# A change to a kernel

A Trainium2 kernel in Tile. Each change is traced through the code before it is run; then its result is given, and at the end why.

## The inputs

The reference program's inputs, by name, type and shape:

~~~text
x: float32 [6250, 128]
src: int32 [100000]
dst: int32 [100000]
edge_type_32: int32 [100000]
node_type_16: int32 [6250]
L0_gnn_Wk: float32 [2, 16, 128, 128]
L0_gnn_Wq: float32 [2, 16, 128, 128]
L0_gnn_Wv: float32 [2, 16, 128, 128]
L0_gnn_Wa: float32 [2, 16, 128, 128]
L0_gnn_Watt: float32 [2, 8, 32, 16, 16]
L0_gnn_Wmsg: float32 [2, 8, 32, 16, 16]
L0_gnn_pri: float32 [2, 8, 32]
L0_gnn_skip: float32 [2, 16]
L0_gnn_ln_g: float32 [2, 128]
L0_gnn_ln_b: float32 [2, 128]
L0_gnn_ff_w: float32 [128, 128]
L0_gnn_ff_b: float32 [128]
~~~

## The kernel

This version passes the check below. Parts that the changes do not touch are left out, as marked.

~~~python
from contextlib import ExitStack
import concourse.bass as bass
import concourse.tile as tile
from concourse import mybir
from concourse.bass import ds
from concourse.masks import make_identity
from concourse._compat import with_exitstack
F32 = mybir.dt.float32
BF16 = mybir.dt.bfloat16
I32 = mybir.dt.int32
AF = mybir.ActivationFunctionType
ALU = mybir.AluOpType
AX = mybir.AxisListType
PSUM = bass.MemoryType.PSUM
DRAM = bass.MemoryType.DRAM
P = 128
J = 17
BIG = 1.0e30
LN_EPS = 1e-5
SB = 4
NC = 4
BINS = P // NC
CH = 4
MOST = 8
HOP = 4.0
ASK = 1.0
SLOTS = 50
HELD = 5 + SLOTS // CH
OWN = (25, 21, 19, 18, 17, 16, 15, 14, 13, 12, 11)
# ... lines 30 to 35 stand in the diff
def bins_of_degrees(lam):
    return max(0, int(lam - 3.0 * lam ** 0.5))
def slots_for(own, bins, low):
    return [P * sum(q == 0 or (q < bins - 1 and k >= low + q) for k in own)
            for q in reversed(range(bins))]
def windows_of_types(n, pad, types, width):
    import math
    low, high = [0], [0]
    for t in range(1, types):
        share = t / types
        mean, dev = pad + n * share, math.sqrt(n * share * (1 - share))
        low.append(max(0, int((mean - 5.0 * dev) // P) * P))
        high.append(int(mean + 5.0 * dev) + 1)
    assert n / types + pad + 5.0 * math.sqrt(n / types) <= width
    return low, high
@with_exitstack
def kernel_body(
    ctx: ExitStack,
    tc: tile.TileContext,
    x: bass.AP,
    src: bass.AP,
    dst: bass.AP,
    etype: bass.AP,
    ntype: bass.AP,
    Wk: bass.AP,
    Wq: bass.AP,
    Wv: bass.AP,
    Wa: bass.AP,
    Watt: bass.AP,
    Wmsg: bass.AP,
    pri: bass.AP,
    skip: bass.AP,
    ln_g: bass.AP,
    ln_b: bass.AP,
    ff_w: bass.AP,
    ff_b: bass.AP,
    out: bass.AP,
):
    nc = tc.nc
    N, D = out.shape
    NP = x.shape[0]
    NT = NP // P
    EC = src.shape[1]
    NCH = EC // J
    L, TY, _, _ = Wk.shape
    _, H, RT, HS, _ = Watt.shape
    HP = H // 2
    TG = RT // 16
    TC = TY // NC
    LOW = bins_of_degrees(P * EC / N)
    CB, SHB = len(OWN), len(SHARED)
    KB = OWN * NC + SHARED
    NB = len(KB)
    OWN0, SHARED0 = CB * P, NC * CB * P
    def riders(k, groups):
        out, lanes = [], [P] * k
        at = max(main for main, _, _, _ in groups) + 1
        for main, first, n, rest in groups:
            assert n * rest + first <= P
            lanes[main] = first
            for g in range(n):
                out.append((at, rest, main, first + g * rest))
                lanes[at] = rest
                at += 1
        assert at == k and all(a >= b for a, b in zip(lanes, lanes[1:]))
        return out, lanes
    tails = {c * CB + i: riders(OWN[i], g) for c in range(NC) for i, g in OWN_TAILS.items()}
    tails.update({NC * CB + i: riders(SHARED[i], g) for i, g in SHARED_TAILS.items()})
    holds = slots_for(OWN, BINS, LOW)
    NR = NB * P
    KO = [sum(KB[:b]) for b in range(NB)]
    KS = sum(KB)
    PAD = P * EC + P
    STB0 = 4
    NEAR = 64
    ROOM = 1024
    AHEAD = 14
    PACK = 1 << 11
    assert LOW <= min(KB) and OWN0 < PACK and SHB * P < PACK and NC * BINS == P
    assert EC < ROOM and (N + 1) * ROOM < 1 << 24
    assert D == P and H * HS == D and H == 8 and HS == 16 and EC % J == 0 and NP > N and L == 2
    assert max(KB) * H + P <= 512 and max(KB) <= P and min(KB) >= CH and NR >= NP and NB <= P and TY == NC * TC
    WIN = SB * P
    LO, HI = windows_of_types(N, NP - N, TY, WIN)
    WC = max(HI[t] - LO[t] for t in range(TY)) + WIN
    WB = -(-WC // P)
    keep = ctx.enter_context(tc.tile_pool(name="keep", bufs=1))
    wts = ctx.enter_context(tc.tile_pool(name="wts", bufs=1))
    dram = ctx.enter_context(tc.tile_pool(name="dram", bufs=1, space=DRAM))
# ... lines 125 to 130 stand in the diff
    ident = keep.tile([P, P], F32, name="ident")
    make_identity(nc, ident)
    ell = keep.tile([P, KS], I32, name="ell")
    neg = keep.tile([P, KS], F32, name="neg")
    degr = keep.tile([P, NB], F32, name="degr")
    nonempty = keep.tile([P, NB], F32, name="nonempty")
    start = keep.tile([P, NB], I32, name="start")
    node = keep.tile([P, NB], I32, name="node")
    row2 = keep.tile([P, TG, NB], I32, name="row2")
    alpha = keep.tile([P, L, NB], F32, name="alpha")
    beta = keep.tile([P, L, NB], F32, name="beta")
    over = keep.tile([1, 1], I32, name="over")
    deepest = keep.tile([1, 1], I32, name="deepest")
    wkqv = wts.tile([P, 3, TY, D], F32, name="wkqv")
    wq0 = wts.tile([P, TY, D], F32, name="wq0")
    wa = wts.tile([P, TY, D], F32, name="wa")
    bdk = wts.tile([P, RT, 2 * HS], F32, name="bdk")
    bdv = wts.tile([P, RT, 2 * HS], F32, name="bdv")
    prit = wts.tile([P, RT], F32, name="prit")
    gt = wts.tile([P, L, D], F32, name="gt")
    bt = wts.tile([P, L, D], F32, name="bt")
    ffw = wts.tile([P, D], F32, name="ffw")
    ffb = wts.tile([1, D], F32, name="ffb")
    one_row = wts.tile([1, P], F32, name="one_row")
    def load_typed(to, w):
        nc.scalar.dma_start(to, w.rearrange("t d o -> d t o"))
    def load_edge_weights(l, heads=range(H)):
        if heads[0] == 0:
            nc.vector.memset(bdk, 0.0)
            nc.vector.memset(bdv, 0.0)
        for h in heads:
            s = slice(h * HS, (h + 1) * HS)
            c = slice((h % 2) * HS, (h % 2 + 1) * HS)
            nc.scalar.dma_start(bdk[s, :, c], Watt[l, h].rearrange("t d o -> d t o"))
            (nc.scalar if l else nc.sync).dma_start(bdv[s, :, c],
                                                    Wmsg[l, h].rearrange("t d o -> d t o"))
            (nc.scalar if l else nc.sync).dma_start(prit[s, :],
                                                    pri[l, h:h + 1, :].to_broadcast([HS, RT]))
    def scale_edge_weights():
        nc.vector.tensor_scalar(prit, prit, 1.0 / float(HS) ** 0.5, None, op0=ALU.mult)
        nc.vector.tensor_tensor(bdk, bdk, prit.unsqueeze(2).to_broadcast([P, RT, 2 * HS]),
                                op=ALU.mult)
    def load_later():
        nc.sync.dma_start(wq0, Wq[0].rearrange("t d o -> d t o"))
        nc.sync.dma_start(wa, Wa[0].rearrange("t d o -> d t o"))
        for l in range(L):
# ... lines 177 to 185 left out
    def rows(ap, i0, k):
# ... lines 187 to 199 left out
    def typed_steps(pool, types, ntb, hT, n, outs):
        types = list(types)
        for j, (t, xm) in enumerate(masked(pool, types, ntb, hT, n)):
# ... lines 203 to 212 left out
    def table_block(pool, ps_pool, kT, vT, i, share, bufs, store, w=1):
        for tg in range(TG):
            tt = slice(tg * 16, (tg + 1) * 16)
            st = pool.tile([P, 16, 2 * D], F32, name="st", bufs=bufs)
            for half, (yT, bd) in enumerate(((kT, bdk), (vT, bdv))):
# ... lines 218 to 235 left out
    pp2 = prep.enter_context(tc.tile_pool(name="prep2", bufs=2))
# ... lines 237 to 288 left out
    fetched = [0]
    def fetch(end):
        while fetched[0] < min(end, NT):
            g = fetched[0]
            nc.gpsimd.indirect_dma_start(
                out=ring[:, g % TY, :], out_offset=None, in_=x,
                in_offset=bass.IndirectOffsetOnAxis(ap=inv[:, g:g + 1], axis=0))
            fetched[0] += 1
    with tc.manual_schedule(engines={mybir.EngineType.Pool, mybir.EngineType.DVE,
                                     mybir.EngineType.PE, mybir.EngineType.Activation}):
# ... lines 299 to 388 left out
        for r in range(N * RT, NP * RT, P):
            n = min(P, NP * RT - r)
            nc.sync.dma_start(tabs[1][r:r + n, :], zeros[:n])
        nc.scalar.copy(units[:, 0], ident)
        nc.scalar.activation(units[:, 1], ident, AF.Copy, scale=float(P))
        nc.gpsimd.tensor_scalar(kvi, srci, float(RT), None, op0=ALU.mult)
# ... lines 395 to 398 left out
        fetch(SB)
# ... lines 400 to 419 left out
    def ordered(got, deg):
# ... lines 421 to 432 left out
        got.append((deg, ptr))
# ... lines 434 to 458 left out
    def degrees(got):
# ... lines 460 to 480 left out
        at = pp.tile([P, 2, NEAR], BF16, name="endat")
        nc.vector.tensor_copy(at, parts[:, :2])
# ... lines 483 to 499 left out
        for c0 in range(0, NEAR, G):
            sl = slice(c0, c0 + G)
            ol = pp2.tile([P, G, P], BF16, name="oc")
            nc.vector.tensor_tensor(ol, at[:, 0, sl].unsqueeze(2).to_broadcast([P, G, P]),
# ... lines 504 to 507 left out
            nc.vector.tensor_tensor(eq, at[:, 1, sl].unsqueeze(2).to_broadcast([P, G, NT]),
# ... lines 509 to 526 left out
    unsorted = nc.values_load(nfi[0:1, 0:1], min_val=0, max_val=P * EC)
    cnt = dram.tile([NP + P, 1], I32, name="cnt")
    order = dram.tile([P * EC, 2], I32, name="order")
    with tc.If(unsorted > 0):
        found = []
        for _ in degrees_any(found):
            pass
# ... lines 534 to 536 left out
        nc.sync.dma_start(cnt[:NP, 0].rearrange("(i p) -> p i", p=P), ptri)
        with tc.For_i(0, EC, 1) as j:
            pair = pp.tile([P, 2], I32, name="pair")
            nc.vector.tensor_copy(pair[:, 0:1], dsti[:, ds(j, 1)])
            nc.vector.tensor_copy(pair[:, 1:2], kvi[:, ds(j, 1)])
# ... lines 542 to 565 left out
            spare = pp.tile([P, 1], F32, name="spare")
            nc.vector.tensor_scalar(spare, rowf, float(NP), None, op0=ALU.add)
            nc.vector.tensor_tensor(df, df, spare, op=ALU.subtract)
            nc.vector.tensor_tensor(df, df, last, op=ALU.mult)
            to = pp.tile([P, 1], I32, name="to")
            nc.vector.tensor_tensor(to, df, spare, op=ALU.add)
# ... lines 572 to 586 left out
    with tc.manual_schedule(engines={mybir.EngineType.Pool}):
        def rank_order():
# ... lines 589 to 695 left out
            for i0, k in superblocks(NT):
# ... lines 697 to 709 left out
                at = pp2.tile([P, SB, P], F32, name="rm", bufs=1)
                nc.vector.tensor_tensor(at[:, :k], oc[:, :k], c_ps[:, :k], op=ALU.mult)
                nc.vector.tensor_reduce(rank[:, i0:i0 + k], at[:, :k], axis=AX.X, op=ALU.add)
# ... lines 713 to 740 left out
            for c, what in enumerate((ptr, deg, nti)):
# ... lines 742 to 749 left out
            for n, (i0, k) in enumerate(superblocks(NT)):
                sl = slice(i0, i0 + k)
                ol, oh, ov = (
                    pool.tile([P, SB, *w], F32, name=f"say_{tag}", tag=tag, bufs=1)
                    for (pool, tag), w in zip(
# ... lines 755 to 777 left out
            nc.vector.tensor_scalar(gap, meta[:, 0], 0.0, float(NP + 1),
# ... lines 779 to 785 left out
            nc.vector.tensor_scalar(some, meta[:, 0], -1.0, float(NP - 1),
# ... lines 787 to 794 left out
            stored = []
            for i0, k in superblocks(NB):
                for b in range(i0, i0 + k):
                    nc.gpsimd.indirect_dma_start(
                        out=ell[:, KO[b]:KO[b] + KB[b]], out_offset=None, in_=kvs[:],
                        in_offset=bass.IndirectOffsetOnAxis(ap=start[:, b:b + 1], axis=0))
                    for slot, n, main, lane in tails.get(b, ((), ()))[0]:
                        nc.sync.dma_start(
                            ell[lane:lane + n, KO[b] + main:KO[b] + main + 1],
                            ell[:n, KO[b] + slot:KO[b] + slot + 1])
                    nc.vector.tensor_scalar(neg[:, KO[b]:KO[b] + KB[b]], colf[:, :KB[b]],
# ... lines 806 to 808 left out
                if stored:
                    nc.gpsimd.dma_start(*stored.pop())
# ... lines 811 to 817 left out
                stored.append((rows(xrd, i0, k), xr[:, :k]))
            nc.gpsimd.dma_start(*stored.pop())
# ... lines 820 to 824 left out
            for l in range(L):
# ... lines 826 to 837 left out
            for b in range(NB):
                lanes = tails[b][1] if b in tails else [P] * KB[b]
# ... lines 840 to 863 left out
        engines = (mybir.EngineType.PE, mybir.EngineType.Activation, mybir.EngineType.DVE)
# ... lines 865 to 868 left out
        def linears0(got, t):
            b0, b1, _ = spans(t)
            old = spans(t - 1)[1] if t else b0
            n = b1 - old
            fetch(b1)
            at = nc.values_load(shift_t[0:1, t:t + 1], engines=engines, min_val=0,
                                max_val=HI[t] - LO[t],
                                skip_runtime_bounds_check_because="held between 0 and the most")
# ... lines 877 to 882 left out
            if t:
                was = spans(t - 1)[0] * P
                for to, of, end in ((hT, held[0], old * P), (kT, held[1], HI[t]),
                                    (vT, held[2], HI[t])):
                    nc.vector.tensor_copy(to[:, :end - LO[t]], of[:, LO[t] - was:end - was])
# ... lines 888 to 899 left out
            for i, yT in enumerate((kT, vT)):
                ps = tlin.tile([P, SB * P], F32, name=f"l{i}")
                nc.tensor.matmul(ps, wkqv[:, i, t, :], hT[:, ds(at, WIN)], start=True, stop=True)
                yield
                if i:
                    nc.vector.tensor_copy(yT[:, ds(at, WIN)], ps)
                else:
                    nc.scalar.copy(yT[:, ds(at, WIN)], ps)
                yield
            held.clear()
            held.update(enumerate((hT, kT, vT)))
            got.append((kT, vT))
        scale_edge_weights()
        tables0 = []
        def put0(st, tg, b):
            put = nc.gpsimd.indirect_dma_start(
                out=tabs[0].rearrange("(n t) c -> n (t c)", t=16),
                out_offset=bass.IndirectOffsetOnAxis(ap=rows1[:, tg, b:b + 1], axis=0),
                in_=st.rearrange("p t c -> p (t c)"), in_offset=None,
                bounds_check=NP * TG - 1, oob_is_err=False)
            for other in tables0:
                tc.declare_no_dep(put.ins, other.ins, reason="rows of other nodes")
            tables0.append(put)
        got, stage = [], ""
        for _ in linears0(got, 0):
            pass
        for t in range(TY):
            b0, _, b1 = spans(t)
            beside = linears0(got, t + 1) if t + 1 < TY else iter(())
            for b in range(b0, b1):
                def store(tg, st, b=b):
                    put0(st, tg, b)
                    fetch(min(b + AHEAD, fetched[0] + 1))
                share = (1,) if stage in ("gathers", "done") else ()
                for half, _ in enumerate(table_block(tp, tnb, *got[t], b - b0, share, STB0, store)):
                    next(beside, None)
                    for _ in range(2 if half % 2 and stage is None else
                                   1 if half % 2 or stage != "gathers" else 0):
                        stage = next(ranking, "done")
            for _ in beside:
                pass
        for _ in ranking:
            pass
    prep.close()
# ... lines 944 to 949 stand in the diff
        ep = ctx2.enter_context(tc.tile_pool(name="ep", bufs=2))
# ... lines 951 to 956 stand in the diff
        one = npl.tile([P, 1], F32, name="one")
        nc.vector.memset(one, 1.0)
        nps = ctx2.enter_context(tc.tile_pool(name="nps", bufs=2 if fast else 5, space=PSUM))
        tps = ctx2.enter_context(tc.tile_pool(name="tps", bufs=1 if fast else 3, space=PSUM))
        if fast:
            pairs = [tps.tile([P, 2, SB * P], F32, name=f"tb{i}") for i in range(3)]
            own_pair = pairs[-1]
            pair_turn = [0]
        def next_pair(n):
            pair_turn[0] += 1
            return pairs[pair_turn[0] % n]
        sbs = []
        if fast:
            named = {f"+{part}": (NC * CB + i0, k, range(TY))
                     for part, (i0, k) in zip("ab", superblocks(SHB))}
            for c in range(NC):
                for part, (i0, k) in zip("cba", superblocks(CB)):
                    named[f"{c}{part}"] = (c * CB + CB - i0 - k, k, range(c * TC, (c + 1) * TC))
            orders = [[named[part] for part in order.split()] for order in ORDERS]
            assert all(sorted(order) == sorted(named) for order in map(str.split, ORDERS))
        else:
            sbs = [(i0, k, range(TY)) for i0, k in superblocks(NB)]
        def types_of(i0, k):
            ntb = npl.tile([P, SB * P], BF16, name="ntb", bufs=4)
            nc.sync.dma_start(
                ntb[:, :k * P],
                typed.rearrange("b p -> (b p)")[i0 * P:(i0 + k) * P].unsqueeze(0)
                .to_broadcast([P, k * P]))
            return ntb
        def old_rows(of, i0, k, tag):
            hr = npl.tile([P, SB, D], F32, name="hr", tag=tag)
            nc.sync.dma_start(hr[:, :k], rows(of, i0, k))
            return hr
        def q_rows(ps, k, tag):
            qT = npl.tile([P, SB * P], F32, name="qT", tag="th")
            nc.scalar.copy(qT[:, :k * P], ps[:, :k * P])
            yield HOP
            tq = transposed(nps, lambda i: qT[:, i * P:(i + 1) * P], k)
            q = ep.tile([P, SB, D], F32, name="q", tag=tag, bufs=2 if tag == "q" else 1)
            nc.scalar.copy(q[:, :k].rearrange("p i d -> p (i d)"), tq[:, :k * P])
            return q
        def queries0(got, i0, k, types):
            ntb, hr = types_of(i0, k), old_rows(xrd, i0, k, "hq")
            yield HOP
            hT = transposed(nps, lambda i: hr[:, i, :], k)
            yield HOP
            ps = nps.tile([P, SB * P], F32, name="nb")
            yield from typed_steps(npl, types, ntb, hT, k * P, [(ps, wq0)])
            yield HOP
            q = yield from q_rows(ps, k, "q")
            got.append((q, ntb))
        homes, own, own_types = [], {}, []
        def settle():
            for ap, n in ((wq0, TY), (wkqv[:, :2], 2 * TY)):
                homes.append([ap.rearrange("p t d -> p (t d)") if n == TY else
                              ap.rearrange("p a t d -> p (a t d)"), n])
            for _ in range(STB - 1):
                st = ep.tile([P, 16, 2 * D], F32, name="st", bufs=STB)
                homes.append([st.rearrange("p t c -> p (t c)"), 32])
            for bd in (bdk, bdv):
                homes.append([bd.rearrange("p t c -> p (t c)"), RT * 2 * HS // P])
            st = ep.tile([P, 64, P], BF16, name="st_types", tag="st", bufs=STB)
            own_types.append(st.rearrange("p b n -> p (b n)"))
        def settled(what, of, i0, k):
            for home in homes:
                if home[1] >= k:
                    to = home[0][:, (home[1] - k) * P:home[1] * P].rearrange(
                        "p (i d) -> p i d", d=D)
                    home[1] -= k
                    nc.sync.dma_start(to, rows(of, i0, k))
                    own[what, i0] = to
                    return to
        def queries1(got, i0, k, types):
            hr = settled("hr", hrd, i0, k)
            ntb = own_types[0][:, i0 * P:(i0 + k) * P]
            nc.sync.dma_start(
                ntb, typed.rearrange("b p -> (b p)")[i0 * P:(i0 + k) * P].unsqueeze(0)
                .to_broadcast([P, k * P]))
            settled("xr", xrd, i0, k)
            yield HOP
            hT = transposed(nps, lambda i: hr[:, i, :], k)
            yield HOP
            ps = nps.tile([P, SB * P], F32, name="nb")
            yield from typed_steps(npl, types, ntb, hT, k * P, [(ps, wkqv[:, 2])])
# ... lines 1041 to 1054 stand in the diff
                for of in (work, pieces):
                    if of:
                        w = of[0]
                        w[2] += w[1] * n
                        while w[2] >= w[3]:
                            w[2] -= w[3]
                            weight = next(w[0], of)
                            if weight is of:
                                of.pop(0)
                                break
                            w[3] = weight or 1.0
            def rush(of, gen):
                while any(w[0] is gen for w in of):
                    for _ in of.pop(0)[0]:
                        pass
            def leave(n):
                for r in results:
                    r[0] -= n
                for _ in range(2):
                    if results and results[0][0] <= 0:
                        put_out(*results.pop(0)[1])
            def slots(s):
                return sum(KB[b] for b in range(sbs[s][0], sbs[s][0] + sbs[s][1]))
            def bundles_of(K, riding):
                if not riding:
                    return [[(0, K, P)]]
                W = K - len(riding)
                lead = MOST if W >= 2 * MOST else 0
                shared = [(W - MOST if lead else 0, W, P)]
                for k in sorted(riding):
                    if shared[-1][2] == riding[k][0]:
                        shared[-1] = (shared[-1][0], k + 1, riding[k][0])
                    else:
                        shared.append((k, k + 1, riding[k][0]))
                return ([[(0, lead, P)]] if lead else []) + [shared] + (
                    [[(lead, W - MOST, P)]] if 0 < lead < W - MOST else [])
            live, query_turn = [], [0]
            steps_of = 20 + 5.5 * HOP, 28 + 5 * HOP
            def query(s, i):
                if l == 0:
                    query_turn[0] = 1 - query_turn[0]
                    q = own_pair[:, 1, query_turn[0] * D:(query_turn[0] + 1) * D]
                    nc.scalar.copy(q, got[s][0][:, i, :])
                    return q, own_pair
# ... lines 1099 to 1101 left out
            def finished(s, i, chunks, kvt, used, a, pair, sums, den):
                i0, k, _ = sbs[s]
                K = KB[i0 + i]
                av = a[:, :K, :]
                nc.vector.tensor_tensor(
                    av, av, neg[:, KO[i0 + i]:KO[i0 + i] + K].unsqueeze(2)
                    .to_broadcast([P, K, H]), op=ALU.subtract if l else ALU.add)
# ... lines 1109 to 1113 left out
                if l:
                    w = pair[:, 1, D:D + K * H].rearrange("p (k h) -> p k h", h=H)
# ... lines 1116 to 1121 left out
                else:
                    w = (pair[:, 1, 2 * D:2 * D + K * H].rearrange("p (k h) -> p k h", h=H)
                         if (2 * D + K * H) <= SB * P else av)
                    nc.vector.tensor_tensor(av, av, m.unsqueeze(1).to_broadcast([P, K, H]),
# ... lines 1126 to 1131 left out
                acc = pair[:, 0].rearrange("p (k c) -> p k c", k=CH)
                late = []
                for j in range(len(chunks) + 1):
                    more = []
                    if j < len(chunks):
                        j0, j1, lanes = chunks[j]
                        v = kvt[j][:lanes, :, D:]
                        parts = [(0, j1 - j0)] if j else [
                            (k0, min(k0 + CH, j1 - j0)) for k0 in range(0, j1 - j0, CH)]
                        for k0, k1 in parts:
                            nc.vector.tensor_tensor(
# ... lines 1143 to 1145 left out
                                w[:lanes, j0 + k0:j0 + k1, :].unsqueeze(3)
                                .to_broadcast([lanes, k1 - k0, H, HS]), op=ALU.mult)
                        more = [v[:, k0:min(k0 + CH, j1 - j0)]
                                for k0 in range(0 if j else CH, j1 - j0, CH)]
                        yield
                    for v in late:
                        to = acc[:v.shape[0], :v.shape[1]]
                        nc.vector.tensor_tensor(to, v, to, op=ALU.add)
                    late = more
                    for r in used[:j]:
                        r[2] = True
                    yield
                nc.vector.tensor_reduce(sums[:, i, :], acc.rearrange("p k c -> p c k"),
                                        axis=AX.X, op=ALU.add)
                if i == k - 1:
                    spread(work, nodes(l, *sbs[s], sums, den, got[s][1], lambda gen: table(s, gen)),
                           steps_of[l] + (HOP * 3.5 if len(sbs[s][2]) > TC else 0)
                           + (0 if l or len(sbs[s][2]) <= TC else 12), pace(s + 1))
            def pace(s):
                s = min(s, len(sbs) - 1)
                share = 0.7 if l == 0 and s > len(sbs) - 3 else 1.0
                return (slots(s) - ASK * KB[sbs[s][0]]) * share
            tables = {}
            def table(s, gen):
                if gen is None:
                    if s - 2 in tables:
                        rush(pieces, tables[s - 2])
                else:
                    tables[s] = gen
                    spread(pieces, gen, 8 * sbs[s][1] + 4, (1.0 if s + 4 < len(sbs) else 0.5) * slots(min(s + 2, len(sbs) - 1)))
            before = iter(())
            q, pair = query(0, 0)
            for s, (i0, k, types) in enumerate(sbs):
                asked = None
                if s + 1 < len(sbs):
                    asked = queries(got, *sbs[s + 1])
                    spread(work, asked, 3 + 4 * HOP + (HOP * 3.5 if len(sbs[s + 1][2]) > TC else 0),
                           ASK * KB[i0])
                sums = ep.tile([P, SB, D], F32, name="sums")
                den = ep.tile([P, SB, H], F32, name="den")
                for i in range(k):
                    b = i0 + i
                    K = KB[b]
                    a = ep.tile([P, max(KB), H], F32, name="a")
                    if SLOTS - room[0] < CH:
# ... lines 1191 to 1197 stand in the diff
                            while k0 < k1:
                                size = min(k1 - k0, SLOTS - pos % SLOTS)
                                n = -(-size // (MOST if lanes == P else size))
                                cut += [(k0 + size * j // n, k0 + size * (j + 1) // n, lanes)
                                        for j in range(n)]
# ... lines 1203 to 1208 stand in the diff
                    def step(end=False):
                        if next(before, then) is then and not then:
                            if i + 1 < k:
                                then.append(query(s, i + 1))
                            elif asked and (end or work == [] or all(w[0] is not asked
                                                                     for w in work)):
                                rush(work, asked)
# ... lines 1216 to 1221 stand in the diff
                            live.remove(r)
                        live.append([room[0], room[0] + c, False])
                        used.append(live[-1])
                        kv = kvr[:, room[0]:room[0] + c]
                        room[0] = (room[0] + c) % SLOTS
                        kvt.append(kv)
                        for j in range(j0, j1):
                            places[j] = kv[:, j - j0, :]
                            if j in riding:
                                n, main, lane = riding[j]
                                nc.sync.dma_start(places[j][:n], places[main][lane:lane + n])
                                continue
                            at = KO[b] + j
                            get = nc.gpsimd.indirect_dma_start(
                                out=kv[:, j - j0, :], out_offset=None, in_=tabs[l][:],
                                in_offset=bass.IndirectOffsetOnAxis(ap=ell[:, at:at + 1], axis=0))
                            if l == 1:
                                for put in puts:
                                    tc.add_manual_dep(
                                        get.ins, put.ins.name,
                                        mybir.DependencyInfo(mybir.DependencyClass.Sync,
                                                             mybir.DependencyReason.DATA),
                                        reason="rows of the table")
                                puts.clear()
                        return kv
                    for bundle in bundles:
                        for (j0, j1, lanes), kv in zip(bundle, [bring(*c[:2]) for c in bundle]):
                            c = j1 - j0
                            kk = kv[:lanes, :, :D]
                            nc.vector.tensor_tensor(
                                kk, kk, q[:lanes].unsqueeze(1).to_broadcast([lanes, c, D]),
                                op=ALU.mult)
                            for r in range(c):
                                if r == c // 3:
                                    nc.vector.tensor_reduce(
                                        a[:lanes, j0:j1, :],
                                        kk.rearrange("p k (h d) -> p k h d", h=H),
# ... lines 1259 to 1264 stand in the diff
                    if not then:
                        step(end=True)
                    before = finished(s, i, chunks, kvt, used, a, pair, sums, den)
                    q, pair = then[0] if then else (None, None)
            for _ in before:
                pass
            while results:
                put_out(*results.pop(0)[1])
            while kept:
                put_out(*kept.pop(0))
            ending.append(l)
            while work or pieces:
                for of in (work, pieces, pieces):
                    if of and next(of[0][0], of) is of:
                        of.pop(0)
            while results:
                put_out(*results.pop(0)[1])
        def normalized(acc, den, i0, k):
            rd = ep.tile([P, SB, H], F32, name="rd")
            nc.vector.reciprocal(rd[:, :k], den[:, :k])
            yield
            nc.vector.tensor_tensor(
                rd[:, :k], rd[:, :k],
                nonempty[:, i0:i0 + k].unsqueeze(2).to_broadcast([P, k, H]), op=ALU.mult)
            yield
            hag = ep.tile([P, SB, D], F32, name="hag", bufs=1)
            nc.vector.tensor_tensor(
                hag[:, :k].rearrange("p i (h d) -> p (i h) d", h=H),
                acc[:, :k].rearrange("p i (h d) -> p (i h) d", h=H),
                rd[:, :k].rearrange("p i h -> p (i h)").unsqueeze(2).to_broadcast([P, k * H, HS]),
                op=ALU.mult)
            return hag
        def rstd_of(mv, k):
            rs = npl.tile([P, SB], F32, name="rs")
            nc.scalar.activation(rs[:, :k], mv[:, :k, 1], AF.Ln, bias=eps)
            v = npl.tile([P, SB], F32, name="v")
            nc.vector.tensor_scalar(v[:, :k], mv[:, :k, 1], LN_EPS, -0.5, op0=ALU.add, op1=ALU.mult)
            yield
            nc.scalar.activation(rs[:, :k], rs[:, :k], AF.Exp, scale=-0.5)
            yield HOP
            t = npl.tile([P, SB], F32, name="t")
            nc.vector.tensor_tensor(t[:, :k], rs[:, :k], rs[:, :k], op=ALU.mult)
            yield
# ... lines 1308 to 1313 left out
        def stats(mv, what, k):
            bn = npl.tile([P, SB, 6], F32, name="bn")
# ... lines 1316 to 1321 left out
        def nodes(l, i0, k, types, sums, den, ntb, table):
            n = k * P
            last = l == L - 1
# ... lines 1325 to 1331 left out
            yield from typed_steps(npl, types, ntb, hT, n, [(y, wa)])
            yield
            th = npl.tile([P, SB * P], F32, name="th")
# ... lines 1335 to 1337 left out
            hb = npl.tile([P, SB, D], F32, name="hb")
# ... lines 1339 to 1345 left out
            hs = npl.tile([P, SB, D], F32, name="hs")
            mv = npl.tile([P, SB, 2], F32, name="mv")
# ... lines 1348 to 1369 left out
            if not last:
                nc.sync.dma_start(rows(hrd, i0, k), hs[:, :k])
            yield 1.0 if last else HOP
            if not last:
                if fast and i0 == sbs[0][0]:
                    scale_edge_weights()
                if fast and len(types) > TC:
                    h2 = npl.tile([P, SB * P], F32, name="h2", tag="hb")
                    nc.scalar.copy(h2[:, :n], hT[:, :n])
                    yield
                    table(None)
                    outs = []
                    outs += [nps.tile([P, SB * P], F32, name="nb") for _ in range(2)]
                    for t, xm in masked(npl, types, ntb, h2, n):
# ... lines 1384 to 1388 left out
                    for j in range(2):
                        to = npl.tile([P, SB * P], F32, name=f"kvT{j}", bufs=2)
                        nc.scalar.copy(to[:, :n], outs[j][:, :n])
                        outs[j] = to
                elif fast:
                    xms = list(masked(npl, types, ntb, hT, n))
                    yield HOP / 2
                    table(None)
                    outs = []
                    for j in range(2):
# ... lines 1399 to 1403 left out
                        to = npl.tile([P, SB * P], F32, name=f"kvT{j}", bufs=2)
                        nc.scalar.copy(to[:, :n], ps[:, :n])
                        outs.append(to)
                else:
                    outs = [nps.tile([P, SB * P], F32, name="nb") for _ in range(3)]
                    typed_linear(npl, types, ntb, hT, n, [(outs[j], wkqv[:, j]) for j in range(3)])
                    for j in range(2):
                        to = npl.tile([P, SB * P], F32, name=f"kvT{j}", bufs=2)
                        nc.scalar.copy(to[:, :n], outs[j][:, :n])
                        outs[j] = to
                if not fast:
                    q = yield from q_rows(outs[2], k, "qn")
                    yield
                    nc.sync.dma_start(rows(qrd[1], i0, k), q[:, :k])
                table(pieces_of(i0, k, outs[0], outs[1], (2,) if final else ()))
                return
            h2 = npl.tile([P, SB * P], F32, name="h2", tag="th")
# ... lines 1421 to 1427 left out
            o = own.get(("xr", i0))
            here = o is not None
            if not here:
                turn[0] = 1 - turn[0]
                o = npl.tile([P, SB * P], F32, name="o", tag=f"kvT{turn[0]}", bufs=2).rearrange(
                    "p (i d) -> p i d", i=SB)
            for i in range(k):
# ... lines 1435 to 1438 left out
                elif here:
                    kept.append((o, i0, i))
                else:
                    results.append([HELD + 2 * i, (o, i0, i)])
        def pieces_of(i0, k, kT, vT, share):
            late = []
            def scatter(tg, st, b):
                put = nc.gpsimd.indirect_dma_start(
                    out=tabs[1].rearrange("(n t) c -> n (t c)", t=16),
                    out_offset=bass.IndirectOffsetOnAxis(ap=row2[:, tg, b:b + 1], axis=0),
                    in_=st.rearrange("p t c -> p (t c)"), in_offset=None,
                    bounds_check=NP * TG - 1, oob_is_err=False)
                if fast:
                    for other in puts:
                        tc.declare_no_dep(put.ins, other.ins, reason="rows of other nodes")
                    puts.append(put)
            def steps(gen):
                for _ in gen:
                    for _ in range(2):
                        for what in late:
                            what[0] -= 1
                        while late and (late[0][0] <= 0 or ending):
                            scatter(*late.pop(0)[1])
                        yield
            for i in range(k):
                def store(tg, st, b=i0 + i):
                    late.append([5, (tg, st, b)])
# ... lines 1466 to 1468 left out
            while late:
                yield from steps(iter((0,)))
        def put_out(o, i0, i):
            b = i0 + i
            put = nc.gpsimd.indirect_dma_start(
                out=out, out_offset=bass.IndirectOffsetOnAxis(ap=node[:, b:b + 1], axis=0),
                in_=o[:, i, :], in_offset=None, bounds_check=N - 1, oob_is_err=False)
            if fast:
                for other in outs_put:
                    tc.declare_no_dep(put.ins, other.ins, reason="rows of other nodes")
                outs_put.append(put)
        def edges_any(l):
            with tc.tile_pool(name="sp", bufs=1) as sp:
                if l == 0:
                    for i0, k, types in sbs:
                        got = []
                        for _ in queries0(got, i0, k, types):
                            pass
                        nc.sync.dma_start(rows(qrd[0], i0, k), got[0][0][:, :k])
# ... lines 1488 to 1499 left out
                rounds = nc.values_load(deepest[0:1, 0:1], min_val=1, max_val=P * EC)
                with tc.For_i(0, rounds, 1):
                    for b in range(NB):
# ... lines 1503 to 1507 left out
                        nc.gpsimd.indirect_dma_start(
                            out=kv, out_offset=None, in_=tabs[l][:],
# ... lines 1510 to 1536 left out
                for i0, k, types in sbs:
                    made = []
                    for _ in nodes(l, i0, k, types, acc[:, i0:i0 + k], den[:, i0:i0 + k],
                                   types_of(i0, k), made.append):
                        pass
                    for gen in made:
                        for _ in gen:
                            pass
        if not fast:
            for i0, k in superblocks(NT):
                n = k * P
                hr = old_rows(x, i0, k, "hr")
                nti4 = npl.tile([P, SB * P], I32, name="nti4")
# ... lines 1550 to 1552 left out
                outs = [nps.tile([P, SB * P], F32, name="nb") for _ in range(2)]
                typed_linear(npl, range(TY), nti4, hT, n, [(outs[j], wkqv[:, j]) for j in range(2)])
                for j in range(2):
                    to = npl.tile([P, SB * P], F32, name=f"kvT{j}", bufs=2)
                    nc.scalar.copy(to[:, :n], outs[j][:, :n])
                    outs[j] = to
                for i in range(k):
                    def store(tg, st, b=i0 + i):
                        nc.sync.dma_start(
                            tabs[0].rearrange("(n g t) c -> g n (t c)", g=TG, t=16)[
                                tg, b * P:(b + 1) * P, :],
                            st.rearrange("p t c -> p (t c)"))
                    for _ in table_block(ep, tps, outs[0], outs[1], i, (), STB, store):
                        pass
        for l in range(L):
            if l == 0:
                for i, w in enumerate((Wk, Wv, Wq)):
# ... lines 1570 to 1579 left out
    full = nc.values_load(over[0:1, 0:1], min_val=0, max_val=1)
    with tc.If(full < 1) as cmp:
        with ExitStack() as ctx2:
            ctx2.enter_context(tc.manual_schedule(engines={mybir.EngineType.Pool}))
# ... lines 1584 to 1594 left out
def kernel(**inputs):
# ... lines 1596 to 1613 left out
    for name, a in given.items():
        arrays[f"in_{name}_dram"] = a
        args.append(nc.dram_tensor(f"in_{name}_dram", a.shape, mybir.dt.from_np(a.dtype),
                                   kind="ExternalInput").ap())
    args.append(nc.dram_tensor("out_0_dram", (n, d), F32, kind="ExternalOutput").ap())
# ... lines 1619 to 1622 left out
~~~

## The check

Each version is built for the chip and then run in the instruction-level simulator with its race detector on. The run must end, and the outputs must be finite and agree with the reference within bounds. A version can fail by a data race, a semaphore race, a deadlock, NaN or inf, wrong values, a read of memory that it has not written, or a refusal by the build. The simulator fills memory that was never written with NaN and refuses most reads of bytes that still belong to an earlier tile. Tile gives a tile its slot at its first write; tiles of one tag take their slots in the order in which the code first writes them, while other ready work may be reordered; a deadlock over slots is found when the kernel is built.

## Change 1, to the kernel above

~~~diff
--- before.py
+++ after.py
@@ -30,6 +30,9 @@
 SHARED = (41, 20, 17, 15, 14)
 ORDERS = ("1c 3c 1a 1b +a 2a 0c 2b 2c 0a +b 3a 3b 0b",
           "0c 3c +b 0b 1a 1c +a 2a 2b 2c 3a 3b 1b 0a")
+PER_SLOT = 2.1, 2.0
+AT_ONCE = 16
+SPARE = 2
 OWN_TAILS = {0: ((23, 76, 1, 52),)}
 SHARED_TAILS = {0: ((27, 58, 2, 35), (28, 48, 10, 8)), 2: ((15, 88, 1, 40),),
                 4: ((8, 64, 1, 64), (7, 84, 4, 11))}
@@ -125,6 +128,7 @@
     tabs = [dram.tile([NP * RT, 2 * D], F32, name=f"tab{l}") for l in range(L)]
     kvs = dram.tile([PAD, 1], I32, name="kvs")
     typed = dram.tile([NB, P], BF16, name="typed")
+    alone_d = dram.tile([L, AT_ONCE, P], I32, name="alone")
     xrd = dram.tile([NR, D], F32, name="xrd")
     hrd = dram.tile([NR, D], F32, name="hrd")
     qrd = [dram.tile([NR, D], F32, name=f"qrd{l}") for l in range(L)]
@@ -944,6 +948,7 @@
     def arm(fast):
         puts = []
         outs_put, results, kept, ending = [], [], [], []
+        stored, lent = ([], []), [0, 0]
         STB = 3 if fast else 2
         room = [0]
         turn = [0]
@@ -951,6 +956,9 @@
         npl = ctx2.enter_context(tc.tile_pool(name="npl", bufs=1))
         if fast:
             kvr = npl.tile([P, SLOTS, 2 * D], F32, name="kv")
+            spare = npl.tile([P, SPARE, 2 * D], F32, name="spare")
+            ell_row = npl.tile([2 * AT_ONCE, P], I32, name="ell_row")
+            spare_busy, to_fetch = [None] * SPARE, []
         eps = npl.tile([P, 1], F32, name="eps")
         nc.vector.memset(eps, LN_EPS)
         nc.scalar.preload_act_table_set("natural_log_exp_and_others")
@@ -1041,14 +1049,61 @@
             yield HOP
             q = yield from q_rows(ps, k, "q")
             got.append((q, ntb))
+        def singles(l):
+            at, owed, out = 0, 12, []
+            for i0, k, _ in orders[l]:
+                for b in range(i0, i0 + k):
+                    at += KB[b]
+                    if b not in tails and KB[b] > CH and at > owed + P / PER_SLOT[l]:
+                        owed += P / PER_SLOT[l]
+                        out.append(b)
+                        at -= 1
+            return out
+        def fetched(l, of, turn):
+            home = spare[:, of]
+            for p0 in range(0, P, AT_ONCE):
+                _, at = nc.values_load_multi_w_load_instructions(
+                    ell_row[turn:turn + 1, p0:p0 + AT_ONCE], engines=(mybir.EngineType.SP,),
+                    min_val=0, max_val=NP * RT - 1,
+                    skip_runtime_bounds_check_because="rows of the table")
+                for p, row in zip(range(p0, p0 + AT_ONCE), at):
+                    get = nc.sync.dma_start(home[p:p + 1, :], tabs[l][ds(row, 1), :])
+                    for put in stored[l]:
+                        tc.add_manual_dep(
+                            get.ins, put.ins.name,
+                            mybir.DependencyInfo(mybir.DependencyClass.Sync,
+                                                 mybir.DependencyReason.DATA),
+                            reason="rows of the table")
+                    stored[l].clear()
+                    yield
         def edges(l):
             sbs[:] = orders[l]
             queries = queries1 if l else queries0
             got, work, pieces = [], [], []
             if l:
                 settle()
+            stored[l].extend(puts)
+            single = singles(l)
+            if not l:
+                for l_ in range(L):
+                    for turn, b in enumerate(singles(l_)):
+                        nc.sync.dma_start(alone_d[l_, turn].unsqueeze(1), ell[:, KO[b]:KO[b] + 1])
+                    n = len(singles(l_))
+                    nc.sync.dma_start(ell_row[l_ * AT_ONCE:l_ * AT_ONCE + n], alone_d[l_, :n])
+            for turn, b in enumerate(single):
+                to_fetch.append([fetched(l, turn % SPARE, l * AT_ONCE + turn), turn % SPARE])
             for _ in queries(got, *sbs[0]):
                 pass
+            owed, all_singles = [0.0], len(single)
+            def fetch(n):
+                owed[0] += n * PER_SLOT[l]
+                while owed[0] >= 1.0 and to_fetch:
+                    gen, of = to_fetch[0]
+                    if spare_busy[of] and not spare_busy[of][2]:
+                        break
+                    owed[0] -= 1.0
+                    if next(gen, to_fetch) is to_fetch:
+                        to_fetch.pop(0)
             def spread(work, gen, steps, slots):
                 work.append([gen, steps / slots, 0.0, 1.0])
             def tick(n):
@@ -1191,7 +1246,8 @@
                         room[0] = 0
                     riding = {k: r for k, *r in tails.get(b, ((), ()))[0]}
                     chunks, bundles, kvt, used, places = [], [], [], [], {}
-                    for bundle in bundles_of(K, riding):
+                    alone = single[:1] == [b]
+                    for bundle in bundles_of(K, riding) if not alone else [[(1, K, P)]]:
                         pos = room[0] + sum(k1 - k0 for k0, k1, _ in chunks)
                         cut = []
                         for k0, k1, lanes in bundle:
@@ -1203,6 +1259,10 @@
                                 k0, pos = k0 + size, pos + size
                         bundles += [cut] if riding and len(bundle) > 1 else [[c] for c in cut]
                         chunks += cut
+                    if alone:
+                        bundles.append([(0, 1, P)])
+                        chunks.append((0, 1, P))
+                        single.pop(0)
                     if riding:
                         nc.vector.memset(a[:, min(riding):K], 0.0)
                     then = []
@@ -1216,6 +1276,18 @@
                                 then.append(query(s + 1, 0))
                     def bring(j0, j1):
                         c = j1 - j0
+                        if alone and j0 == 0:
+                            of = lent[l] % SPARE
+                            lent[l] += 1
+                            while to_fetch and len(to_fetch) + lent[l] > all_singles:
+                                while spare_busy[of] and not spare_busy[of][2]:
+                                    next(before)
+                                for _ in to_fetch.pop(0)[0]:
+                                    pass
+                            spare_busy[of] = [0, 0, False]
+                            used.append(spare_busy[of])
+                            kvt.append(spare[:, of:of + 1])
+                            return kvt[-1]
                         for r in [r for r in live if r[0] < room[0] + c and r[1] > room[0]]:
                             while not r[2]:
                                 next(before)
@@ -1259,6 +1331,7 @@
                                         axis=AX.X, op=ALU.add)
                                 step()
                                 tick(1.0)
+                            fetch(c)
                             leave(c / CH)
                     for _ in before:
                         pass
~~~

### Trace

1. The hunks in order.
- Constants `PER_SLOT = 2.1, 2.0`, `AT_ONCE = 16`, `SPARE = 2`.
- DRAM tile `alone_d`, [2, 16, 128] int32.
- Python lists `stored`, `lent`.
- Pool `npl` gains `spare` [128, 2, 256] fp32 and `ell_row` [32, 128] int32.
- `singles(l)` picks blocks. `fetched` loads row numbers into SP registers and issues one-row DMAs from `tabs[l]` into `spare[:, of]`. `edges` copies columns of `ell` through `alone_d` into `ell_row`, and defines a local `fetch`.
- For a picked block the bundle becomes `(1, K, P)`.
- Chunk `(0, 1, P)` is appended last.
- `bring` returns `spare[:, of:of + 1]` for that chunk.
- `fetch(c)` runs after each chunk.

2. Do the picked blocks fit 16 rows? `KS` = 4 × 181 + 107 = 831. For l = 0 the threshold starts at 12 + 60.95 and rises by 60.95 per pick, so at most 13 picks; for l = 1 it rises by 64, at most 12 picks. Order 0 by hand: "1c" is blocks 19 to 21, K = 13, 12, 11, `at` = 36. "3c" is blocks 41 to 43 and ends at `at` = 72, below 72.95; "1a" starts with block 11 (a tail), `at` = 97, then block 12 (K = 21), `at` = 118 > 72.95, the first pick. Rows 0 to 12 and 16 to 27 lie inside the 32 of `ell_row`.

3. Who writes `ell_row` before it is read? At l = 0, `alone_d[l_, turn]` gets `ell[:, KO[b]:KO[b] + 1]` for every turn below n, and `alone_d[l_, :n]` is then read; rows n to 15 are never touched. `fetched` reads row `l * AT_ONCE + turn` with turn below `len(single)`, the same n because `singles` depends only on `l`. `ell` was filled before `prep.close()`. These are plain tile accesses, and Tile orders them.

4. Are the row numbers within bounds? They are the values `ell[:, KO[b]]` that the replaced gather used at j = 0 on all 128 partitions of `tabs[l]`, whose row count is `NP * RT`. The DMA moves one row of 256 fp32 into one partition, fp32 to fp32, from SP, which is a plain copy. `ds(row, 1)` uses SP registers on the SP queue. Picked blocks are outside `tails`, so `riding` is empty and slot 0 has no riders.

5. Is the chunk arithmetic still right? For a picked block with K = 13, where the ring's end does not cut it, the bundle `(1, 13, P)` has size 12, n = 2, giving chunks (1, 7), (7, 13), then (0, 1). Scores go to `a[:lanes, j0:j1, :]`; for c = 1, `r == c // 3` holds at r = 0, so column 0 is written. In `finished`, chunk 0 is split by `CH`, and `w[:lanes, j0 + k0:j0 + k1, :]` indexes by `j0`. The last chunk adds `spare`'s V half into `acc[:, :1]`. Can chunk 0 be shorter than 4 and leave part of `acc` unwritten? `if SLOTS - room[0] < CH` resets the ring, so size is at least 4; the smallest K is 11, so K − 1 ≥ 10; sizes up to 8 stay whole, and size 9 splits as 9 // 2 = 4. The line that first writes `acc` is partly left out.

6. Reuse of the two spare slots. `len(to_fetch) + lent[l] > all_singles` at the first pick reads 13 + 1 > 13 while generator 0 is unfinished, so it is drained; once it was popped, 12 + 1 > 13 is false. Generator t is therefore fully issued before pick t reads its slot. Generator t + 2 shares the slot with pick t. It heads `to_fetch` only after generator t + 1 is popped. Could that happen before pick t marks the slot busy? Each generator costs 129 units of `owed`, at 2.1 per slot about 61.4 slots, so generator t + 2 would begin near slot 61.4 × (t + 2), while pick t comes just past 12 + 60.95 × (t + 1), delayed by at most a tail block and the next (41 + 20 occurs only as "+a", 25 + 21 otherwise). The forced drains only advance generator t itself.

7. The first picks in order 0: counts after 1c, 3c give 72 with no pick; "1a" is blocks 11 to 14: 97 (tail), 118 > 72.95 pick 0, 136 > 133.9 pick 1, 153; "1b": 170, 186, 201 > 194.9 pick 2, 214; "+a": 255 (tail), then block 45 at 275 > 255.8, pick 3. Generator 5 shares slot 1 with pick 3 and begins near 5 × 61.4 = 307, after 275. Generator 4 shares slot 0 with pick 2 at 201 and begins near 246. Block 22 is a tail (299), block 23 reaches 320 > 316.8, pick 4; generator 6 begins near 368. The margin holds on this stretch.

8. Order 1, 64.5 slots per generator, threshold 76 + 64t: 0c, 3c give 72 with no pick; "+b" 89 tail, 104 > 76 pick 0, 117 tail; "0b" 134, 150 > 140 pick 1, 178; "1a" 203 tail, 224 > 204 pick 2, 260; "1c" 273 > 268 pick 3, 295; "+a" 336 tail, 356 > 332 pick 4; "2a" 380 tail, 401 > 396 pick 5. Generator 7 begins near 451, after 401, and generator 6 near 387, after 356. A marked slot is released only by `r[2] = True` after the add of its chunk: `used[:j]` covers the last chunk at j = `len(chunks)`, and `fetch` breaks until then.

9. Ordering against the table writes. `tabs[0]` is written by `put0` before the branch, and `puts` is empty at l = 0; the new reads are tracked reads of the same DRAM tile. At l = 1, `stored[1]` copies `puts` before the gathers clear it, and only the first one-row DMA gets the `Sync` edges. Later ones issue from the same SP sequencer; the Trainium skill, "DMA: Bandwidth & Descriptors", states that the semaphore wait happens on the issuing sequencer before dispatch. The later DMAs are traced after the first but SP is not under `manual_schedule`; each is also a tracked read of `tabs[1]`.

10. Cycles and space. SP's row DMAs wait on VectorE reads traced earlier, and `spare`, `ell_row` take one slot each for the whole arm. `npl` grows by 2048 + 512 bytes per partition; the total cannot be formed from the printed lines. Sixteen SP registers are live per load; the Trainium skill does not say how many a sequencer has.

11. Weighing. No step reaches a fault: indices, first writes, slot reuse and chunk order all close on printed lines. The riskiest new access is the read `tabs[l][ds(row, 1), :]` at l = 1, closed by `stored[l].extend(puts)` with the manual `Sync` edges. A refusal over registers or SBUF space remains the residual risk. The version is expected to pass.

Verdict before the run: it passes the check (chance of passing: 62 in 100).

### Result

The version passed the check.

## Why change 1 passed

A near version read memory that it had not written, or went out of bounds:

~~~text
RuntimeError: Attempt to read data for DRAM tensor alone_67 accessed memory that's partially uninitialized
~~~

From that version to this one:

~~~diff
--- before.py
+++ after.py
@@ -1089,5 +1089,6 @@
                     for turn, b in enumerate(singles(l_)):
                         nc.sync.dma_start(alone_d[l_, turn].unsqueeze(1), ell[:, KO[b]:KO[b] + 1])
-                nc.sync.dma_start(ell_row, alone_d.rearrange("l s p -> (l s) p"))
+                    n = len(singles(l_))
+                    nc.sync.dma_start(ell_row[l_ * AT_ONCE:l_ * AT_ONCE + n], alone_d[l_, :n])
             for turn, b in enumerate(single):
                 to_fetch.append([fetched(l, turn % SPARE, l * AT_ONCE + turn), turn % SPARE])
~~~

The change holds at the bounce of `ell` columns through `alone_d`, where it could most easily have broken. The tile has 2 × 16 rows, but `alone_d[l_, turn]` is written only for the blocks that `singles(l_)` picks. That is 13 picks in layer 0 and 12 in layer 1, so 7 of 32 rows are never written.

The near version copied `alone_d.rearrange("l s p -> (l s) p")`, all 32 rows, and was stopped on `alone_67` as "partially uninitialized". The deciding rule comes from that message: a DMA source must be written in full, even where the copied bytes go unused.

This version reads `alone_d[l_, :n]` with `n = len(singles(l_))`, exactly the written rows. `fetched` reads `ell_row` rows 0 to 12 and 16 to 27 only. On a chip the wider copy would likely be harmless (not run).

The pass alone leaves one point open, which a count closes. `fetch` tests only the last marked user of a slot. In order 0, pick 9 is brought after 669 slots, or 1405 units, and generators 0 to 10 cost 11 × 129 = 1419. Generator 11 so begins only after pick 9 has marked its slot, and `fetch` then breaks until its release.

The trace in hindsight. Step 3 decided it: `alone_d[l_, :n]` reads only written rows.

In step 7 the narrowest margin is pick 0's: `fetch` has counted 117 slots, against 122.9 for generator 2.

Step 7 stopped at pick 4, so it did not show step 11's "slot reuse … close on printed lines" for the later picks.

Steps 2, 7 and 8 rested on the left-out `superblocks`, and step 5 on a left-out write of `acc`. The result settles registers and SBUF space, not slot reuse.

To carry over. When a change adds a staging tile sized by a constant and fills it in a loop of computed length, count the rows written and check that every later copy is cut to that count. When prefetches share a few slots under a paced counter, run the count to the last trip of every order.
